# A change to a kernel

A Trainium2 kernel in raw Bass. Each change is traced through the code before it is run; then its result is given, and at the end why.

## The inputs

From the reference program:

~~~python
kernel_name = 'mk_macaron_d1_jaxref_r4_4d12ae'
~~~

The reference program's inputs, by name, type and shape:

~~~text
L0_attn_x: float32 [8, 1024, 256]
L0_attn_maa_x: float32 [256]
L0_attn_maa_w: float32 [256]
L0_attn_maa_k: float32 [256]
L0_attn_maa_v: float32 [256]
L0_attn_maa_r: float32 [256]
L0_attn_maa_g: float32 [256]
L0_attn_maa_w1: float32 [256, 160]
L0_attn_maa_w2: float32 [5, 32, 256]
L0_attn_Wr: float32 [256, 256]
L0_attn_Wk: float32 [256, 256]
L0_attn_Wv: float32 [256, 256]
L0_attn_Wo: float32 [256, 256]
L0_attn_gate_w1: float32 [256, 64]
L0_attn_gate_w2: float32 [64, 256]
L0_attn_time_decay: float32 [256]
L0_attn_decay_w1: float32 [256, 64]
L0_attn_decay_w2: float32 [64, 256]
L0_attn_u: float32 [4, 64]
L0_attn_ln_g: float32 [256]
L0_attn_ln_b: float32 [256]
L0_ffn_router_w: float32 [16, 256]
L0_ffn_router_b: float32 [16]
L0_ffn_w1: float32 [16, 256, 1024]
L0_ffn_b1: float32 [16, 1024]
L0_ffn_w2: float32 [16, 1024, 256]
L0_ffn_b2: float32 [16, 256]
~~~

## The kernel

This version passes the check below. Parts that the changes do not touch are left out, as marked.

~~~python
import concourse.bass as bass
from concourse import mybir
from contextlib import ExitStack
F32 = mybir.dt.float32
F32R = mybir.dt.float32r
U32 = mybir.dt.uint32
ALU = mybir.AluOpType
ACT = mybir.ActivationFunctionType
AX = mybir.AxisListType
P = 128
T = 8192
SEQ = 1024
D = 256
DC = D // P
E = 16
TOPK = 2
# ... lines 17 to 19 left out
NT = T // P
GQ = 4
NG = NT // GQ
GT = GQ * P
BS = 256
NB = CAP // BS
H = 4
N = 64
LEVELS = 7
# ... lines 29 to 48 left out
    def __init__(self, eng, sem, base=0):
        self.eng, self.sem, self.base, self.n = eng, sem, base, 0
# ... lines 51 to 96 left out
        def sb(name, shape, dt=F32):
            return ctx.enter_context(nc.sbuf_tensor(f"{tag}r_{name}", shape, dt))
        def ps(name, shape):
            return ctx.enter_context(nc.psum_tensor(f"{tag}r_{name}", shape, F32))
        def sem(name):
            return S.sem(f"{tag}_{name}")
        RING = 4
        XRING = 8
        xin = [sb(f"xin{u}", [P, GQ, D]) for u in range(XRING)]
        row = [sb(f"row{u}", [P, GQ, ROW]) for u in range(RING)]
# ... lines 107 to 134 left out
        scattered = [sem(f"scattered{u}") for u in range(RING)]
# ... lines 136 to 150 left out
        tiles = lambda g: slice(g * GQ, (g + 1) * GQ)
# ... lines 152 to 302 left out
                def prefix(g):
                    u = g % 2
                    pe.wait_ge(counts_ready, g + 1)
                    pe.wait_ge(seen_ready, g + 1)
                    pe.matmul(pC[u][:, :, :], S.before[:, :], cnt[u][:, :, :], start=True, stop=False)
                    for j in range(GQ - 1):
                        pe.matmul(pC[u][:, j + 1:, :], S.ones[:, :],
                                  cnt[u][:, j:j + 1, :].to_broadcast([P, GQ - 1 - j, E]), start=False, stop=False)
                    pe.matmul(pC[u][:, :, :], S.ones[:, :], seen[u][:, :].unsqueeze(1).to_broadcast([P, GQ, E]),
                              start=False, stop=True).then_inc(prefix_ready, 1)
# ... lines 313 to 339 left out
                def normalise(g):
                    u = g % 2
                    act.wait_ge(shift_ready, g + 1)
                    if g >= RING:
                        act.wait_ge(scattered[g % RING], g // RING * (16 * GQ * TOPK))
                    for q in range(GQ):
                        t = act.activation(row[g % RING][:, q, 0:D], xin[g % XRING][:, q, :], ACT.Identity,
                                           bias=shift[u][:, q:q + 1], scale=rstd[u][:, q:q + 1])
                    t.then_inc(xn_ready, 1)
# ... lines 349 to 383 left out
def experts(nc, S, tag):
    with ExitStack() as ctx:
        def sb(name, shape, dt=F32):
            return ctx.enter_context(nc.sbuf_tensor(f"{tag}e_{name}", shape, dt))
        def ps(name, shape):
            return ctx.enter_context(nc.psum_tensor(f"{tag}e_{name}", shape, F32))
        def sem(name):
            return S.sem(f"{tag}_{name}")
# ... lines 392 to 395 left out
        UNITS = CAP // BS
# ... lines 397 to 409 left out
        to = [sb(f"to{m}", [P, 2], U32) for m in range(UNITS)]
# ... lines 411 to 420 left out
        turned = sem("turned")
# ... lines 422 to 453 left out
        with nc.Block() as block:
# ... lines 455 to 634 left out
            def _(dve):
# ... lines 636 to 639 left out
                def split_x(i, u, m):
# ... lines 641 to 643 left out
                    ts = slice(m % 2 * BS, m % 2 * BS + BS)
# ... lines 645 to 665 left out
                def out(i, u, m):
# ... lines 667 to 677 left out
                    dve.tensor_tensor(ob[m][:, :, :], pO[:, banks, D:2 * D],
                                      b2[u][:, :].unsqueeze(1).to_broadcast([P, 2, D]), ALU.add).then_inc(out_part, 1)
                    dve.wait_ge(out_part, n + 1)
                    dve.tensor_tensor(ob[m][:, :, :], pO[:, banks, 0:D], ob[m][:, :, :],
                                      ALU.add).then_inc(out_ready, 1)
# ... lines 683 to 717 left out
def mix_and_route(nc, S):
    with ExitStack() as ctx:
        def sb(name, shape, dt=F32):
# ... lines 721 to 727 stand in the diff
        mv = sb("mv", [P, GQ, 2])
        rstd = [sb(f"rstd{u}", [P, GQ]) for u in range(2)]
        shift = [sb(f"shift{u}", [P, GQ]) for u in range(2)]
        xT = [sb(f"xT{u}", [P, DC, GT + 1]) for u in range(2)]
# ... lines 732 to 743 stand in the diff
        RP = [sb(f"RP{u}", [P, DC, GT]) for u in range(2)]
        KS = [sb(f"KS{u}", [P, DC, GT]) for u in range(2)]
        RU = sb("RU", [P, DC, GT])
        V = [sb(f"V{u}", [P, GQ, D]) for u in range(2)]
        G = [sb(f"G{u}", [P, GQ, D]) for u in range(2)]
        A = sb("A", [P, 2 * 2 * GQ, N])
        Af = sb("Af", [P, 2 * 2 * GQ, P])
        KR = sb("KR", [P, GQ, D])
        xn = KR
# ... lines 753 to 759 stand in the diff
        minus_half = sb("minus_half", [P, GQ * H])
        rvar = sb("rvar", [P, GQ * H])
        row = [sb(f"row{u}", [P, GQ, ROW]) for u in range(RING)]
        sidx = [sb(f"sidx{u}", [P, GQ, TOPK], U32) for u in range(RING)]
# ... lines 764 to 786 left out
        ch = sb("ch", [P, 8, DC])
        maa_w1 = sb("maa_w1", [P, DC, P + N])
        maa_w2 = sb("maa_w2", [P, D])
        maa_w2r = sb("maa_w2r", [N, D])
        Wr, Wk, Wv, Wo = (sb(n, [P, DC, D]) for n in ("Wr", "Wk", "Wv", "Wo"))
# ... lines 792 to 794 left out
        dgw2 = sb("dgw2", [P, D])
        ln_g = sb("ln_g", [P, D])
        ln_b = sb("ln_b", [P, D])
        PP = ctx.enter_context(nc.psum_tensor("m_PP", [P, 2, GT], F32))
# ... lines 799 to 803 left out
        STRIPS = [0, 4, 1, 2]
        REST = 3
# ... lines 806 to 815 left out
        x_loaded = [sem(f"x_loaded{u}") for u in range(XIN)]
        x_stored = [sem(f"x_stored{u}") for u in range(XOUT)]
# ... lines 818 to 824 left out
        rate_ready, w_ready, tot_done, rp_done, ks_done = (
            sem(n) for n in ("rate_ready", "w_ready", "tot_done", "rp_done", "ks_done"))
        prod_ready, prod_used, af_ready, av_done = (sem(n) for n in ("prod_ready", "prod_used", "af_ready", "av_done"))
        state_done, y_ready, gates_ready, yg_ready, yr_ready = (
            sem(n) for n in ("state_done", "y_ready", "gates_ready", "yg_ready", "yr_ready"))
        pt_full, pt_free = sem("pt_full"), sem("pt_free")
        full = [sem(f"full{k}") for k in range(NBK)]
        free = [sem(f"free{k}") for k in range(NBK)]
        rshift_ready, rown_ready, row_ready, dif_ready, ex_ready, counts_ready, seen_ready = (
            sem(n) for n in ("rshift_ready", "rown_ready", "row_ready", "dif_ready", "ex_ready", "counts_ready",
# ... lines 835 to 837 left out
        scattered = [sem(f"scattered{u}") for u in range(RING)]
        in_grp, out_grp = (S.acc[a][0:T, :].rearrange("(g q p) d -> g p q d", p=P, q=GQ) for a in "ab")
        STEPS = range(-2, NG + 3)
        live = lambda g: 0 <= g < NG
        tiles = lambda g: slice(g * GQ, (g + 1) * GQ)
        KRT, IN, ROUTE, YG = "KRT", "IN", "ROUTE", "YG"
        turns, fills, roots, turn_of = {}, {}, {}, [0] * NBK
        for s in STEPS:
            for name, g in ((KRT, s - 1), (ROUTE, s - 2), (IN, s + 2), (YG, s - 1)):
                if live(g):
                    turns[name, g] = len(turns)
# ... lines 849 to 862 stand in the diff
                    turn_of[k] += 1
        def hold(eng, s, n):
            if n > 0:
                eng.wait_ge(s, n)
        def bank(name, g):
            return B[fills[name, g][0]]
        def filled(eng, name, g):
            if live(g):
                k, n = fills[name, g]
                eng.wait_ge(full[k], n + 1)
        def drained(eng, name, g):
            if live(g):
                k, n = fills[name, g]
                eng.wait_ge(free[k], n + 1)
        def drains(ins, name, g):
            ins.then_inc(free[fills[name, g][0]], 1)
        def turned(eng, name, g):
            if live(g):
                eng.wait_ge(pt_full, turns[name, g] + 1)
# ... lines 882 to 885 left out
            return g // 2 * 14 + g % 2 * 8
# ... lines 887 to 893 stand in the diff
        flat = lambda t: t[:, :, :].rearrange("p c t -> p (c t)")
# ... lines 895 to 898 left out
        with nc.Block() as block:
            @block.sync
            def _(sp):
                def load(g):
                    if live(g):
                        drained(sp, "O1", g - XIN)
                        sp.dma_start(xin[g % XIN][:, :, :], in_grp[g]).then_inc(x_loaded[g % XIN], 16)
                for g in range(3):
                    load(g)
                for dst, src in loads:
                    sp.dma_start(dst, src).then_inc(weights_loaded, 16)
# ... lines 910 to 912 left out
                for g in range(NG):
                    drained(sp, "O0", g)
                    drained(sp, "O1", g)
                    sp.dma_start(out_grp[g], xout[g % XOUT][:, :, :]).then_inc(x_stored[g % XOUT], 16)
                    load(g + XIN)
                for u in range(XOUT):
                    sp.wait_ge(x_stored[u], len(range(u, NG, XOUT)) * 16)
            @block.vector
            def _(dve):
# ... lines 922 to 932 left out
                def norm_in(g):
                    dve.wait_ge(x_loaded[g % XIN], g // XIN * 16 + 16)
# ... lines 935 to 953 left out
                def centre_wv():
# ... lines 955 to 960 left out
                    dve.tensor_tensor(by_head, by_head, wv_mean[:, :].unsqueeze(2).to_broadcast([P, DC * H, N]),
# ... lines 962 to 968 stand in the diff
                    filled(dve, "LG", g - 1)
                    for k in range(DC):
                        dve.scalar_tensor_tensor(out=xxx[:, k, :], in0=xx[:, k, :], scalar=ch[:, 0, k:k + 1],
                                                 in1=x[:, k, 1:GT + 1], op0=ALU.mult,
                                                 op1=ALU.add).then_inc(xxx_ready, 1)
                def mix_in(g, m):
                    f, k = mix_of(m)
                    filled(dve, f"M{m}", g)
                    hold(dve, mixed, g * 10 + m - TMP + 1)
# ... lines 978 to 989 stand in the diff
                        hold(dve, af_ready, g * 3)
                        hold(dve, prod_used, g * 7)
# ... lines 992 to 997 left out
                    to, frm = A[:, :, :], PP[:, :, :].rearrange("p h (a n) -> p (h a) n", n=N)
# ... lines 999 to 1007 left out
                def decay_right(g, l):
                    dve.wait_ge(prod_ready, g * 8 + l + 2)
                    if l == 0:
                        dve.wait_ge(w_ready, g + 1)
# ... lines 1012 to 1041 left out
                    dve.sem_inc(free[fills["U", g][0]], 1)
# ... lines 1043 to 1074 left out
                    drains(dve.tensor_tensor(logit[:, :, :], bank("L", g)[:, 0:GQ * E].rearrange("p (q e) -> p q e", e=E),
                                             S.rb[:, :].unsqueeze(1).to_broadcast([P, GQ, E]), ALU.add), "L", g)
# ... lines 1077 to 1114 left out
                def assign(g):
# ... lines 1116 to 1126 left out
                    if g >= RING:
                        dve.wait_ge(scattered[w], g // RING * (16 * GQ * TOPK))
# ... lines 1129 to 1151 left out
                def factors(g, l):
                    if live(g):
                        decay_right(g, l)
                        decay_left(g, l)
                def keep(g, n):
                    if live(g):
                        take(g, n)
# ... lines 1159 to 1171 stand in the diff
                        masks()
                        centre_wv()
                    factors(L, 1)
# ... lines 1175 to 1207 stand in the diff
                def totals(g):
                    pool.wait_ge(w_ready, g + 1)
                    for l in range(LEVELS):
# ... lines 1211 to 1217 left out
                        to = part_of[l + 1] if l + 1 < LEVELS else whole[g % 2]
                        pool.tensor_tensor(to[:, :], pieces(l)[:, :, 0], pieces(l)[:, :, 1],
                                           ALU.mult).then_inc(tot_done, 1)
                def mix_add(g, m):
                    f, k = mix_of(m)
                    drained(pool, f"M{m}", g)
                    filled(pool, last_use[f], g - 1)
                    pool.tensor_tensor(xf[f][:, k, :], tmp[m % TMP][:, :], xT[g % 2][:, k, 1:GT + 1],
                                       ALU.add).then_inc(mixed, 1)
                def root(g, m_, r_, h_, ready, done, part):
                    pool.wait_ge(ready, g + 1)
                    pool.tensor_scalar(r_[:, :], m_[:, :, 1], 1e-5, None, ALU.add).then_inc(root_part, 1)
# ... lines 1230 to 1234 left out
                def root_in(g):
                    hold(pool, xn_ready, g - 1)
                    root(g, mv, rstd[g % 2], shift[g % 2], mv_ready, shift_ready, roots[IN, g])
                def root_route(g):
                    hold(pool, rown_ready, g)
                    root(g, rmv, rrstd, rshift, rmv_ready, rshift_ready, roots[ROUTE, g])
                def root_spread(g):
# ... lines 1242 to 1254 stand in the diff
                def gate(g):
                    pool.wait_ge(y_ready, g * 2 + 2)
                    pool.wait_ge(gates_ready, g * 2 + 2)
                    pool.tensor_tensor(Y[:, :, :], Y[:, :, :], G[g % 2][:, :, :], ALU.mult).then_inc(yg_ready, 1)
                def scatter(g, qs):
# ... lines 1260 to 1263 left out
                    for q in qs:
                        if g * GQ + q < SLABS:
                            pool.wait_ge(S.emptied["b"][g * GQ + q], 16)
                        for k in range(TOPK):
                            pool.indirect_dma_start(
                                S.slots["b"][:, :], bass.IndirectOffsetOnAxis(ap=sidx[w][:, q, k:k + 1], axis=0),
                                row[w][:, q, :], None, bounds_check=E * CAP - 1,
                                oob_is_err=False).then_inc(scattered[w], 16)
# ... lines 1272 to 1279 left out
                for s in STEPS:
                    if s == -1:
                        pool.wait_ge(weights_loaded, 16 * len(loads))
# ... lines 1283 to 1309 stand in the diff
                    turned(act, name, g)
                    act.copy(to, PT[:, :, :]).then_inc(pt_free, 1)
# ... lines 1312 to 1317 stand in the diff
                    turned(act, IN, g - 1)
                    filled(act, "U", g - 3)
                    for q in range(GQ):
                        t = act.activation(xn[:, q, :], xin[g % XIN][:, q, :], ACT.Identity,
                                           bias=shift[g % 2][:, q:q + 1], scale=rstd[g % 2][:, q:q + 1])
                    t.then_inc(xn_ready, 1)
                def arrived(g):
                    hold(act, mixed, (g - 1) * 10)
                    hold(act, xxx_ready, (g - 1) * 2)
                    if g == 0:
                        act.wait_ge(cleared, 1)
                    if g % 2:
                        untied(act, IN, g - 1)
                        act.copy(xT[1][:, :, 0:1], xT[0][:, :, GT:GT + 1])
                    untie(IN, g, xT[g % 2][:, :, 1:GT + 1])
                def normalise_route(g):
                    w = g % RING
                    act.wait_ge(rshift_ready, g + 1)
                    if g >= RING:
                        act.wait_ge(scattered[w], g // RING * (16 * GQ * TOPK))
# ... lines 1338 to 1341 left out
                def outputs(g):
                    hold(act, yr_ready, g)
                    turned(act, YG, g - 1)
                    for h in range(2):
                        filled(act, f"Y{h}", g)
                        src = bank(f"Y{h}", g)[:, :].rearrange("p (a n) -> p a n", n=N)
                        at = lambda t: heads(t).rearrange("p (a h) n -> p a h n", h=2)[:, :, h, :]
                        act.copy(at(Y), src).then_inc(y_ready, 1)
                        drains(act.activation(at(Y2), src, ACT.Square), f"Y{h}", g)
                def low(g):
# ... lines 1352 to 1364 stand in the diff
                        filled(act, f"K{k}", g)
                        drains(act.copy(KS[g % 2][:, k, :], bank(f"K{k}", g)[:, :]), f"K{k}", g)
                def queries(g):
                    filled(act, "Y1", g - 2)
                    hold(act, prod_ready, (g - 1) * 8 + 1)
                    for k in range(DC):
                        filled(act, f"R{k}", g)
# ... lines 1372 to 1390 stand in the diff
                    act.activation(wl[:, :], wl[:, :], ACT.Exp).then_inc(rate_ready, 1)
                    act.wait_ge(rate_ready, g + 1)
# ... lines 1393 to 1404 stand in the diff
                def shares(g):
                    act.wait_ge(dif_ready, g + 1)
                    act.activation(ex[g % 2][:, :], dif[g % 2][:, :], ACT.Exp).then_inc(ex_ready, 1)
                for s in STEPS:
                    L, F, X, K, R = s, s + 1, s + 2, s - 1, s - 2
                    if s == -1:
                        act.wait_ge(weights_loaded, 16 * len(loads))
                    if live(K):
                        key_rows(K)
                    if live(F):
# ... lines 1415 to 1449 stand in the diff
                    k, n = fills[name, g]
                    hold(pe, free[k], n)
                    return B[k]
                def fills_up(ins, name, g):
                    ins.then_inc(full[fills[name, g][0]], 1)
                def level(g, n):
                    ks, rp = KS[g % 2], RP[g % 2] if n else RU
                    if n == 0:
                        for name in ("K0", "K1", "R0", "R1"):
                            drained(pe, name, g)
# ... lines 1460 to 1466 left out
                    for r in range(2):
                        for q in range(GQ):
                            to = slice((r * GQ + q) * N, (r * GQ + q + 1) * N)
                            for c in range(2 if n < 7 else 1):
                                ts = slice(q * P + c * N, q * P + c * N + N)
                                ss = ts if n < 7 else slice(q * P + N, q * P + P)
                                for h in range(2):
                                    rows = slice(h * N, h * N + N)
# ... lines 1475 to 1488 left out
                def turn_in(g):
                    pe.wait_ge(xn_ready, g + 1)
                    turn(IN, g, lambda q, k: xn[:, q, k * P:(k + 1) * P], by_channel)
# ... lines 1492 to 1494 left out
                def turn_out(g):
                    pe.wait_ge(yr_ready, g + 1)
                    turn(YG, g, lambda q, k: Y2[:, q, k * P:(k + 1) * P], by_channel)
                def updates(g):
                    untied(pe, KRT, g)
                    drained(pe, "V0", g)
                    drained(pe, "V1", g)
# ... lines 1502 to 1509 left out
                def inside(g):
                    pe.wait_ge(af_ready, g * 3 + 3)
                    for h in range(2):
                        b = fill(f"Y{h}", g)
                        for q in range(GQ):
                            for r in range(2):
                                cs = slice(r * P + h * N, r * P + h * N + N)
                                t = pe.matmul(b[:, q * P + r * N:q * P + r * N + N], Af[:, h * 8 + r * GQ + q, :],
                                              V[g % 2][:, q, cs], start=(q == 0 and r == 0), stop=False,
                                              skip_group_check=True)
                    t.then_inc(av_done, 1)
# ... lines 1521 to 1551 stand in the diff
                    b = {name: fill(name, g) for name in ("DW", "GW")}
                    for k in range(DC):
                        for name, w, f, o in (("DW", dw1, 0, 0), ("GW", gw1, 4, N)):
# ... lines 1555 to 1557 left out
                def project(g, name, w, f):
                    pe.wait_ge(mixed, g * 10 + mixes[f])
                    for a in range(DC):
                        b = fill(f"{name}{a}", g)
# ... lines 1562 to 1573 stand in the diff
                        pe.wait_ge(wv_centred, 1)
                    for a in range(2):
                        b = fill(f"V{a}", g)
                        for q in range(2):
                            for k in range(DC):
                                ts = slice((2 * a + q) * P, (2 * a + q + 1) * P)
# ... lines 1580 to 1593 stand in the diff
                        b = fill(f"O{a}", g)
                        for q in range(2):
                            for k in range(DC):
                                ts = slice((2 * a + q) * P, (2 * a + q + 1) * P)
# ... lines 1598 to 1608 left out
                def prefix(g):
                    u = g % 2
                    pe.wait_ge(counts_ready, g + 1)
                    pe.wait_ge(seen_ready, g + 1)
                    b = fill("C", g)[:, 0:GQ * E].rearrange("p (q e) -> p q e", e=E)
                    pe.matmul(b, S.before[:, :], cnt[u][:, :, :], start=True, stop=False)
                    for j in range(GQ - 1):
                        pe.matmul(b[:, j + 1:, :], S.ones[:, :],
                                  cnt[u][:, j:j + 1, :].to_broadcast([P, GQ - 1 - j, E]), start=False, stop=False)
                    fills_up(pe.matmul(b, S.ones[:, :], seen[u][:, :].unsqueeze(1).to_broadcast([P, GQ, E]),
                                       start=False, stop=True), "C", g)
                for s in STEPS:
                    if s == -2:
                        pe.wait_ge(weights_loaded, 16 * len(loads))
                    L, F, X, K, R = s, s + 1, s + 2, s - 1, s - 2
                    if live(L):
                        level(L, 0)
# ... lines 1626 to 1679 stand in the diff
        self.slots, self.acc, self.emptied = {}, {}, {}
    def sem(self, name):
        s = self.nc.alloc_semaphore(name=name)
        self.stage_sems.append(s)
        return s
# ... lines 1685 to 1697 left out
def program(nc, x, rwT, rb, w1, b1T, w2, b2, chvec, maa_w1, maa_w2, Wr, Wk, Wv, Wo, gw1, gw2, dw1, dw2,
            ln_g, ln_b, out):
    with ExitStack() as ctx:
        S = Shared(nc, ctx)
        def sb(name, shape, dt=F32):
            return ctx.enter_context(nc.sbuf_tensor(name, shape, dt))
        S.var_ready = S.sem("var_ready")
        S.rstd_ready = S.sem("rstd_ready")
        S.passed = S.sem("passed")
        S.spare_zeroed = S.sem("spare_zeroed")
        for a in "ab":
            S.emptied[a] = [S.sem(f"emptied_{a}{j}") for j in range(SLABS)]
        S.n_roots = {"a": 0}
        S.x, S.w1, S.w2, S.out = x, w1, w2, out
# ... lines 1712 to 1715 left out
        S.empty = sb("empty", [P, SLABS, ROW])
        S.spare = sb("spare", [P, SLABS], U32)
        S.token = sb("token", [P, NT], U32)
        S.b1 = sb("b1", [P, E * FC])
        S.b2 = b2
        S.rb = sb("rb", [P, E])
        S.rwT = sb("rwT", [P, DC, E])
        S.eps = sb("eps", [P, 2])
        S.ident = sb("ident", [P, P])
        S.before = sb("before", [P, P])
        S.ones = sb("ones", [P, P])
        S.iota_i = sb("iota_i", [P, E], mybir.dt.int32)
        S.iota_f = sb("iota_f", [P, E])
        rows = lambda w: w.rearrange("(c p) n -> p c n", p=P)
        S.loads = [(S.b1[:, :], b1T), (S.rb[:, :], rb.partition_broadcast(P)), (S.rwT[:, :, :], rows(rwT))]
        S.mix_weights = (chvec, rows(maa_w1), maa_w2, [rows(w) for w in (Wr, Wk, Wv, Wo)], rows(gw1), gw2,
                         rows(dw1), dw2, ln_g, ln_b)
# ... lines 1733 to 1775 left out
~~~

## The check

Each version is built for the chip and then run in the instruction-level simulator with its race detector on. The run must end, and the outputs must be finite and agree with the reference within bounds. A version can fail by a data race, a semaphore race, a deadlock, NaN or inf, wrong values, a read of memory that it has not written, or a refusal by the build. The simulator fills memory that was never written with NaN and refuses most reads of bytes that still belong to an earlier tile. The race detector takes semaphore waits and drains, with what follows from them, as order. Queue order serves between TensorE's matmuls and transposes, except in the row-tile case below; on another engine it does not order a compute instruction's write after an earlier compute instruction's read, whatever the distance. It also counts as data races, when nothing orders them, two engines on one PSUM bank and 32-partition quadrant, reads included; two matmuls from different row tiles of one tiling mode into one bank and quadrant; and two Pool instructions in which different Q7 cores both read or both write the same 16 partitions, the cores being counted from each operand's start partition. A wait on an engine's compute instruction covers its earlier compute instructions. Most reads of SBUF or PSUM bytes last written under another tensor's name are refused, padding included.

## Change 1, to the kernel above

~~~diff
--- before.py
+++ after.py
@@ -721,7 +721,7 @@
             return ctx.enter_context(nc.sbuf_tensor(f"m_{name}", shape, dt))
         def sem(name):
             return S.sem(f"m_{name}")
-        XIN, XOUT, RING = 4, 3, 4
+        XIN, XOUT, RING = 4, 3, 3
         xin = [sb(f"xin{u}", [P, GQ, D]) for u in range(XIN)]
         xout = [sb(f"xout{u}", [P, GQ, D]) for u in range(XOUT)]
         st = sb("st", [P, GQ, 6])
@@ -732,12 +732,12 @@
         xx = sb("xx", [P, DC, GT])
         xxx = sb("xxx", [P, DC, GT])
         lora = sb("lora", [P, GT])
-        lorag = sb("lorag", [N, GT])
+        lorag = sb("lorag", [N, GT // 2])
         TMP = 3
         tmp = [sb(f"tmp{j}", [P, GT]) for j in range(TMP)]
         xf = [sb(f"xf{f}", [P, DC, GT]) for f in range(5)]
-        twg = sb("twg", [P, GT])
-        wl = xx[:, :, :].rearrange("p c t -> p (c t)")
+        twg = [sb(f"twg{u}", [P, GT]) for u in range(2)]
+        wl = sb("wl", [P, DC * GT])
         W = sb("W", [P, DC * GT])
         part_of = [W] + [sb(f"tot{l}", [P, DC * GT >> l]) for l in range(1, LEVELS)]
         whole = [sb(f"whole{u}", [P, DC * GQ]) for u in range(2)]
@@ -753,7 +753,7 @@
         St = sb("St", [P, 2 * GQ, 2, N])
         Y = sb("Y", [P, GQ, D])
         Y2 = sb("Y2", [P, GQ, D])
-        Gb = sb("Gb", [P, GQ, D])
+        Gb = KR
         ygT = sb("ygT", [P, DC, GT])
         var = sb("var", [P, GQ * H])
         mvar = sb("mvar", [P, GQ * H])
@@ -849,14 +849,15 @@
             for name, g in ((ROUTE, s - 2), (IN, s + 2)):
                 if live(g):
                     roots[name, g] = 3 * len(roots) + 3
-            order = [("M8", s + 1, 0), ("M9", s + 1, 3), ("DW", s + 1, 1), ("GW", s + 1, 2),
-                     ("U", s - 1, 0), ("K0", s + 1, 3), ("K1", s + 1, 1),
-                     ("Y0", s - 1, 2), ("Y1", s - 1, 3), ("WA", s + 1, 1), ("WB", s + 1, 0),
-                     ("L", s - 2, 1), ("R0", s + 1, 0), ("R1", s + 1, 2),
-                     ("V0", s + 1, 3), ("V1", s + 1, 0), ("C", s - 2, 2),
-                     ("LA", s + 2, 1), ("LG", s + 2, 3),
-                     ("O0", s - 1, 0), ("O1", s - 1, 2), ("G0", s + 1, 1), ("G1", s + 1, 3)]
-            order += [(f"M{m}", s + 2, (0, 2, 1, 3)[m % 4]) for m in range(8)]
+            order = [("DW", s + 1, 0), ("GW", s + 1, 1), ("M4", s + 1, 2), ("M5", s + 1, 3),
+                     ("U", s - 1, 0), ("M6", s + 1, 2), ("M7", s + 1, 3),
+                     ("WA", s + 1, 1), ("G0", s, 2), ("K0", s + 1, 3), ("K1", s + 1, 0),
+                     ("WB", s + 1, 1), ("G1", s, 2), ("Y0", s - 1, 3), ("Y1", s - 1, 0),
+                     ("M8", s + 1, 1), ("M9", s + 1, 2), ("V0", s + 1, 1), ("V1", s + 1, 2),
+                     ("L", s - 2, 3), ("R0", s + 1, 0), ("R1", s + 1, 1),
+                     ("LA", s + 2, 2), ("LG", s + 2, 0), ("C", s - 2, 1),
+                     ("M0", s + 2, 2), ("M1", s + 2, 3), ("O0", s - 1, 0), ("O1", s - 1, 1),
+                     ("M2", s + 2, 2), ("M3", s + 2, 3)]
             for name, g, k in order:
                 if live(g):
                     fills[name, g] = (k, turn_of[k])
@@ -887,7 +888,7 @@
         def chunks(g):
             return GQ if g % 2 == 0 else GQ - 1
         def mix_of(m):
-            return (STRIPS[m % 4], m // 4) if m < 8 else (REST, m - 8)
+            return (STRIPS[m // 4 * 2 + m % 2], m // 2 % 2) if m < 8 else (REST, m - 8)
         last_use = {0: "DW", 4: "GW", 1: "K1", 2: "V1", 3: "R1"}
         mixes = {f: 1 + max(m for m in range(10) if mix_of(m)[0] == f) for f in range(5)}
         heads = lambda t: t[:, :, :].rearrange("p q (h n) -> p (q h) n", n=N)
@@ -962,7 +963,6 @@
                                       ALU.subtract).then_inc(wv_centred, 1)
                 def differences(g):
                     untied(dve, IN, g)
-                    hold(dve, w_ready, g)
                     x = xT[g % 2]
                     c(dve.tensor_tensor(xx[:, :, :], x[:, :, 0:GT], x[:, :, 1:GT + 1], ALU.subtract))
                     c.settle()
@@ -978,12 +978,12 @@
                     drains(dve.scalar_tensor_tensor(out=tmp[m % TMP][:, :], in0=bank(f"M{m}", g)[:, :],
                                                     scalar=ch[:, 1 + f, k:k + 1], in1=xx[:, k, :],
                                                     op0=ALU.add, op1=ALU.mult), f"M{m}", g)
-                def clamp(g):
+                def clamp(g, k):
+                    name = ("WA", "WB")[k]
                     hold(dve, w_ready, g)
-                    for k, name in enumerate(("WA", "WB")):
-                        filled(dve, name, g)
-                        drains(dve.tensor_scalar(wl[:, k * GT:(k + 1) * GT], bank(name, g)[:, :], ch[:, 6, k:k + 1],
-                                                 10.0, ALU.add, ALU.min), name, g)
+                    filled(dve, name, g)
+                    drains(dve.tensor_scalar(wl[:, k * GT:(k + 1) * GT], bank(name, g)[:, :], ch[:, 6, k:k + 1],
+                                             10.0, ALU.add, ALU.min), name, g)
                 def take(g, n):
                     dve.wait_ge(prod_ready, g * 8 + n + 1)
                     if n == 0:
@@ -1159,13 +1159,16 @@
                 for s in STEPS:
                     L, F, X, K, R, Z = s, s + 1, s + 2, s - 1, s - 2, s - 3
                     keep(L, 0)
-                    if live(F):
-                        for m in range(8, 10):
-                            mix_in(F, m)
                     if live(R):
                         norm_route(R)
+                    if live(F):
+                        for m in range(4, 6):
+                            mix_in(F, m)
                     factors(L, 0)
                     keep(L, 1)
+                    if live(F):
+                        for m in range(6, 8):
+                            mix_in(F, m)
                     if live(X):
                         norm_in(X)
                     if s == -2:
@@ -1175,33 +1178,41 @@
                     keep(L, 2)
                     if live(K):
                         state(K)
+                    if live(F):
+                        clamp(F, 0)
                     factors(L, 2)
                     keep(L, 3)
                     if live(F):
-                        clamp(F)
+                        clamp(F, 1)
                     if live(Z):
                         assign(Z)
                     factors(L, 3)
                     keep(L, 4)
-                    if live(R):
-                        choose(R)
+                    if live(F):
+                        for m in range(8, 10):
+                            mix_in(F, m)
+                    if live(X):
+                        differences(X)
                     factors(L, 4)
                     keep(L, 5)
                     if live(K):
                         spread(K)
-                    if live(X):
-                        differences(X)
+                    if live(R):
+                        choose(R)
                     factors(L, 5)
                     keep(L, 6)
                     if live(K):
                         gated(K)
+                    factors(L, 6)
                     if live(R):
                         places(R)
-                    factors(L, 6)
+                    if live(X):
+                        for m in range(2):
+                            mix_in(X, m)
                     if live(K):
                         add_out(K)
                     if live(X):
-                        for m in range(8):
+                        for m in range(2, 4):
                             mix_in(X, m)
             @block.gpsimd
             def _(pool):
@@ -1242,13 +1253,15 @@
                     pool.wait_ge(var_ready, g + 1)
                     hold(pool, yr_ready, g)
                     pool.tensor_tensor(rvar[:, :], mvar[:, :], minus_half[:, :], ALU.pow).then_inc(rvar_ready, 1)
-                def gates(g):
+                def shift_gates(g):
                     drained(pool, "G0", g)
                     drained(pool, "G1", g)
+                    filled(pool, "U", g)
+                    turned(pool, IN, g + 3)
                     hold(pool, yr_ready, g)
-                    hold(pool, yg_ready, g)
                     pool.tensor_tensor(Gb[:, :, :], G[g % 2][:, :, :], ln_b[:, :].unsqueeze(1).to_broadcast([P, GQ, D]),
                                        ALU.mult).then_inc(gates_ready, 1)
+                def scale_gates(g):
                     pool.tensor_tensor(G[g % 2][:, :, :], G[g % 2][:, :, :],
                                        ln_g[:, :].unsqueeze(1).to_broadcast([P, GQ, D]),
                                        ALU.mult).then_inc(gates_ready, 1)
@@ -1283,27 +1296,34 @@
                     L, F, X, K, R, Z = s, s + 1, s + 2, s - 1, s - 2, s - 3
                     if live(L):
                         totals(L)
+                    if live(R):
+                        root_route(R)
+                    if live(F):
+                        for m in range(4, 6):
+                            mix_add(F, m)
+                    if live(F):
+                        for m in range(6, 8):
+                            mix_add(F, m)
+                    if live(X):
+                        root_in(X)
+                    if live(K):
+                        shift_gates(K)
+                        scale_gates(K)
+                    if live(Z):
+                        scatter(Z, (0, 1))
                     if live(F):
                         for m in range(8, 10):
                             mix_add(F, m)
-                    if live(R):
-                        root_route(R)
-                    if live(X):
-                        root_in(X)
-                    if live(K):
-                        gates(K)
-                    if live(Z):
-                        scatter(Z, (0, 1))
                     if live(K):
                         gate(K)
                         root_spread(K)
                     if live(Z):
                         scatter(Z, (2, 3))
                     if live(X):
-                        for m in range(8):
+                        for m in range(4):
                             mix_add(X, m)
                 for u in range(RING):
-                    pool.wait_ge(scattered[u], NG // RING * 16 * GQ * TOPK)
+                    pool.wait_ge(scattered[u], len(range(u, NG, RING)) * 16 * GQ * TOPK)
             @block.scalar
             def _(act):
                 def untie(name, g, to):
@@ -1312,6 +1332,7 @@
                 def key_rows(g):
                     filled(act, "U", g - 1)
                     turned(act, IN, g + 2)
+                    hold(act, yr_ready, g)
                     untie(KRT, g, KR[:, :, :].rearrange("p (a q) d -> p a (q d)", a=2))
                 def normalise(g):
                     act.wait_ge(shift_ready, g + 1)
@@ -1352,13 +1373,13 @@
                     filled(act, "M9", g - 1)
                     for name, to in (("LA", lora[:, :]), ("LG", lorag[:, :])):
                         filled(act, name, g)
-                        drains(act.activation(to, bank(name, g)[0:to.shape[0], :], ACT.Tanh), name, g)
+                        drains(act.activation(to, bank(name, g)[0:to.shape[0], 0:to.shape[1]], ACT.Tanh), name, g)
                 def narrow(g):
-                    filled(act, "WB", g - 1)
-                    filled(act, "G1", g - 1)
+                    filled(act, "WB", g - 2)
+                    filled(act, "G1", g - 2)
                     for name, rows in (("DW", slice(0, N)), ("GW", slice(N, P))):
                         filled(act, name, g)
-                        drains(act.activation(twg[rows, :], bank(name, g)[rows, :], ACT.Tanh), name, g)
+                        drains(act.activation(twg[g % 2][rows, :], bank(name, g)[rows, :], ACT.Tanh), name, g)
                 def keys(g):
                     turned(act, KRT, g - 2)
                     for k in range(DC):
@@ -1372,19 +1393,19 @@
                         act.copy(RP[g % 2][:, k, :], bank(f"R{k}", g)[:, :])
                         drains(act.activation(RU[:, k, :], bank(f"R{k}", g)[:, :], ACT.Identity,
                                               scale=ch[:, 7, k:k + 1]), f"R{k}", g)
-                def rows_out(name, t, g):
-                    for a in range(2):
-                        filled(act, f"{name}{a}", g)
-                        drains(act.copy(t[g % 2][:, 2 * a:2 * a + 2, :],
-                                        bank(f"{name}{a}", g)[:, :].rearrange("p (q d) -> p q d", d=D)),
-                               f"{name}{a}", g)
+                def rows_out(name, a, t, g):
+                    filled(act, f"{name}{a}", g)
+                    drains(act.copy(t[g % 2][:, 2 * a:2 * a + 2, :],
+                                    bank(f"{name}{a}", g)[:, :].rearrange("p (q d) -> p q d", d=D)),
+                           f"{name}{a}", g)
                 def values(g):
                     hold(act, av_done, g - 1)
                     filled(act, "U", g - 2)
-                    rows_out("V", V, g)
-                def gates(g):
+                    for a in range(2):
+                        rows_out("V", a, V, g)
+                def gates(g, a):
                     hold(act, yg_ready, g - 1)
-                    rows_out("G", G, g)
+                    rows_out("G", a, G, g)
                 def decays(g):
                     drained(act, "WA", g)
                     drained(act, "WB", g)
@@ -1393,12 +1414,13 @@
                     for s in (rp_done, ks_done, tot_done):
                         hold(act, s, (g - 1) * 7 + 1)
                     act.activation(W[:, :], wl[:, :], ACT.Exp, scale=-1.0).then_inc(w_ready, 1)
-                def assemble(g):
+                def assemble_left(g):
                     act.wait_ge(prod_ready, g * 8 + 8)
                     hold(act, av_done, g)
                     if g == 0:
                         act.wait_ge(cleared, 1)
                     act.copy(Af[0:N, :, N:P], PP[0:N, :, :].rearrange("p h (a n) -> p (h a) n", n=N)).then_inc(af_ready, 1)
+                def assemble(g):
                     act.wait_ge(prod_used, g * 7 + 7)
                     act.copy(Af[0:N, :, 0:N], A[0:N, :, :]).then_inc(af_ready, 1)
                     act.copy(Af[N:P, :, N:P], A[N:P, :, :]).then_inc(af_ready, 1)
@@ -1415,35 +1437,38 @@
                         narrow(F)
                     if live(R):
                         normalise_route(R)
+                    if live(L):
+                        gates(L, 0)
                     if live(F):
                         keys(F)
+                    if live(X):
+                        normalise(X)
                     if live(R):
                         filled(act, "O1", K - 1)
                         untie(ROUTE, R, xTr[:, :, :])
+                    if live(L):
+                        gates(L, 1)
                     if live(X):
-                        normalise(X)
+                        arrived(X)
                     if live(F):
                         decays(F)
                     if live(K):
                         outputs(K)
                     if live(F):
+                        values(F)
                         queries(F)
-                    if live(X):
-                        arrived(X)
                     if live(R):
                         shares(R)
-                    if live(F):
-                        values(F)
                     if live(X):
                         low(X)
+                    if live(L):
+                        assemble_left(L)
                     if live(K):
                         filled(act, "O1", K - 1)
                         filled(act, "L", R)
                         untie(YG, K, ygT[:, :, :])
                     if live(L):
                         assemble(L)
-                    if live(F):
-                        gates(F)
             @block.tensor
             def _(pe):
                 def fill(name, g):
@@ -1521,31 +1546,47 @@
                 def across(g):
                     pe.wait_ge(rp_done, g * 7 + 7)
                     hold(pe, state_done, states(g) + 2 * (GQ - 1))
-                    for h in range(2):
-                        rows = slice(h * N, h * N + N)
-                        for q in range(GQ):
-                            for r in range(2):
+                    for q in range(GQ):
+                        for r in range(2):
+                            for h in range(2):
+                                rows = slice(h * N, h * N + N)
                                 t = pe.matmul(bank(f"Y{h}", g)[:, q * P + r * N:q * P + r * N + N],
                                               RP[g % 2][rows, r, q * P:(q + 1) * P], St[rows, g % 2 * GQ + q, r, :],
                                               start=False, stop=(q == GQ - 1 and r == 1), skip_group_check=True)
-                        fills_up(t, f"Y{h}", g)
+                                if q == GQ - 1 and r == 1:
+                                    fills_up(t, f"Y{h}", g)
                 def low(g):
                     pe.wait_ge(xxx_ready, g * 2 + 2)
-                    for name, o, n in (("LA", 0, P), ("LG", P, N)):
-                        b = fill(name, g)
-                        for k in range(DC):
-                            t = pe.matmul(b[0:n, :], maa_w1[:, k, o:o + n], xxx[:, k, :], start=(k == 0), stop=(k == 1))
-                        fills_up(t, name, g)
+                    b = fill("LA", g)
+                    for k in range(DC):
+                        t = pe.matmul(b[:, :], maa_w1[:, k, 0:P], xxx[:, k, :], start=(k == 0), stop=(k == 1))
+                    fills_up(t, "LA", g)
+                    b = fill("LG", g)
+                    for k in range(DC):
+                        for a in range(2):
+                            t = pe.matmul(b[32 * a:32 * a + 32, 0:GT // 2], maa_w1[:, k, P + 32 * a:P + 32 * a + 32],
+                                          xxx[:, k, a * GT // 2:(a + 1) * GT // 2], start=(k == 0), stop=(k == 1),
+                                          tile_position=(0, 32 * a), skip_group_check=True)
+                    fills_up(t, "LG", g)
                 def mixes_of(g, ms):
+                    drained(pe, "LA", g)
                     for m in ms:
                         f, k = mix_of(m)
-                        j = m % 4 if m < 8 else m - 8
-                        drained(pe, "LA" if m < 8 else "LG", g)
+                        j = STRIPS.index(f)
                         b = fill(f"M{m}", g)
-                        src, w = (lora, maa_w2) if m < 8 else (lorag, maa_w2r)
-                        fills_up(pe.matmul(b[:, :], w[32 * j:32 * j + 32, k * P:(k + 1) * P],
-                                           src[32 * j:32 * j + 32, :], start=True, stop=True,
+                        fills_up(pe.matmul(b[:, :], maa_w2[32 * j:32 * j + 32, k * P:(k + 1) * P],
+                                           lora[32 * j:32 * j + 32, :], start=True, stop=True,
                                            tile_position=(32 * j, 0)), f"M{m}", g)
+                def mixes_of_rest(g):
+                    drained(pe, "LG", g)
+                    for a in range(2):
+                        for k in range(DC):
+                            j = k ^ a
+                            b = bank(f"M{8 + k}", g) if a else fill(f"M{8 + k}", g)
+                            t = pe.matmul(b[:, j * GT // 2:(j + 1) * GT // 2], maa_w2r[32 * j:32 * j + 32, k * P:(k + 1) * P],
+                                          lorag[32 * j:32 * j + 32, :], start=True, stop=True, tile_position=(32 * j, 0))
+                            if a:
+                                fills_up(t, f"M{8 + k}", g)
                 def narrow(g):
                     pe.wait_ge(mixed, g * 10 + mixes[0])
                     pe.wait_ge(mixed, g * 10 + mixes[4])
@@ -1562,12 +1603,12 @@
                         for k in range(DC):
                             t = pe.matmul(b[:, :], w[:, k, a * P:(a + 1) * P], xf[f][:, k, :], start=(k == 0), stop=(k == 1))
                         fills_up(t, f"{name}{a}", g)
-                def rates(g):
+                def rate(g, k):
+                    name = ("WA", "WB")[k]
                     drained(pe, "DW", g)
-                    for k, name in enumerate(("WA", "WB")):
-                        b = fill(name, g)
-                        fills_up(pe.matmul(b[:, :], dgw2[0:N, k * P:(k + 1) * P], twg[0:N, :], start=True, stop=True),
-                                 name, g)
+                    b = fill(name, g)
+                    fills_up(pe.matmul(b[:, :], dgw2[0:N, k * P:(k + 1) * P], twg[g % 2][0:N, :], start=True, stop=True),
+                             name, g)
                 def values(g):
                     pe.wait_ge(mixed, g * 10 + mixes[2])
                     if g == 0:
@@ -1580,14 +1621,13 @@
                                 t = pe.matmul(b[:, q * D:(q + 1) * D], xf[2][:, k, ts], Wv[:, k, :],
                                               start=(k == 0), stop=(k == 1))
                         fills_up(t, f"V{a}", g)
-                def gates(g):
+                def gates(g, a):
                     drained(pe, "GW", g)
-                    for a in range(2):
-                        b = fill(f"G{a}", g)
-                        for q in range(2):
-                            ts = slice((2 * a + q) * P, (2 * a + q + 1) * P)
-                            t = pe.matmul(b[:, q * D:(q + 1) * D], twg[N:P, ts], dgw2[N:P, :], start=True, stop=True)
-                        fills_up(t, f"G{a}", g)
+                    b = fill(f"G{a}", g)
+                    for q in range(2):
+                        ts = slice((2 * a + q) * P, (2 * a + q + 1) * P)
+                        t = pe.matmul(b[:, q * D:(q + 1) * D], twg[g % 2][N:P, ts], dgw2[N:P, :], start=True, stop=True)
+                    fills_up(t, f"G{a}", g)
                 def output(g):
                     untied(pe, YG, g)
                     for a in range(2):
@@ -1626,54 +1666,62 @@
                     if live(K):
                         turn_keys(K)
                     if live(F):
-                        mixes_of(F, range(8, 10))
                         narrow(F)
+                        mixes_of(F, range(4, 6))
                     if live(L):
                         level(L, 1)
                     if live(K):
                         updates(K)
                     if live(F):
-                        project(F, "K", Wk, 1)
+                        mixes_of(F, range(6, 8))
                     if live(L):
                         level(L, 2)
-                    if live(K):
-                        inside(K)
                     if live(F):
-                        rates(F)
+                        rate(F, 0)
+                    if live(L):
+                        gates(L, 0)
+                    if live(F):
+                        project(F, "K", Wk, 1)
                     if live(R):
                         turn_route(R)
                     if live(L):
                         level(L, 3)
+                    if live(F):
+                        rate(F, 1)
+                    if live(L):
+                        gates(L, 1)
+                    if live(X):
+                        turn_in(X)
+                    if live(K):
+                        inside(K)
+                    if live(L):
+                        level(L, 4)
                     if live(K):
                         across(K)
+                    if live(F):
+                        mixes_of_rest(F)
+                        values(F)
+                    if live(L):
+                        level(L, 5)
                     if live(R):
                         logits(R)
-                    if live(L):
-                        level(L, 4)
                     if live(F):
                         project(F, "R", Wr, 3)
-                    if live(X):
-                        turn_in(X)
-                    if live(L):
-                        level(L, 5)
-                    if live(F):
-                        values(F)
-                    if live(R):
-                        prefix(R)
                     if live(L):
                         level(L, 6)
                     if live(X):
                         low(X)
+                    if live(R):
+                        prefix(R)
+                    if live(L):
+                        level(L, 7)
+                    if live(X):
+                        mixes_of(X, range(0, 2))
                     if live(K):
                         turn_out(K)
-                    if live(L):
-                        level(L, 7)
-                    if live(K):
                         output(K)
-                    if live(F):
-                        gates(F)
                     if live(X):
-                        mixes_of(X, range(8))
+                        mixes_of(X, range(2, 4))
 class Shared:
     def __init__(self, nc, ctx):
         self.nc, self.ctx, self.stage_sems = nc, ctx, []
~~~

### Trace

1. Hunks in order.
- `RING` 4 to 3: `row`, `sidx`, `scattered`.
- `lorag` becomes `[N, GT // 2]`; `twg` doubled; `wl` gets its own tensor.
- `Gb = KR`, already shared with `xn`.
- `order`: new fill order and banks 0 to 3.
- `mix_of`: new map from m to (f, k).
- `differences` loses `hold(dve, w_ready, g)`.
- `clamp` split per k; DVE schedule reordered.
- Pool `gates` split into `shift_gates` and `scale_gates`, waits changed; Pool schedule; final `scattered` wait.
- `key_rows` gains `hold(act, yr_ready, g)`.
- ACT `low` reads `0:to.shape[1]` columns; `narrow` uses `twg[g % 2]`; `rows_out` and `gates` per half; `assemble_left` split; ACT schedule.
- PE `across` loop order; `low` LG layout; `mixes_of`, new `mixes_of_rest`; `rate`, `gates` per half; PE schedule.

2. `mix_of`. With `STRIPS = [0, 4, 1, 2]`: m=0..7 give (0,0), (4,0), (0,1), (4,1), (1,0), (2,0), (1,1), (2,1); m=8,9 give (3,0), (3,1). So `mixes` = {0:3, 4:4, 1:7, 2:8, 3:10}. Pool adds m=0..3 of g in step g-2 and m=4..9 in step g-1, so `mixed` still counts g*10+m+1 in order. `j = STRIPS.index(f)` gives strips 0,1,0,1,2,3,2,3, each matching its f. The map is consistent.

3. LG producer, before the change. `b[0:n, :]` with n=64, `maa_w1[:, k, P:P+N]`, all 512 tokens of `xxx`. `lorag` held 64 low-rank columns for all 512 tokens. The consumer took `j = m - 8`, `k = m - 8`:
- M8 = `maa_w2r[0:32, 0:128]` against `lorag[0:32, :]`.
- M9 = `maa_w2r[32:64, 128:256]` against `lorag[32:64, :]`.

Each output half contracts over only 32 rows for the single stream f=3. That works only if rows 0:32 and 32:64 of `lorag` hold the same rank-32 strip, duplicated so that two row tiles run together. Independent strips per channel half would not form one low-rank mix of the same kind as m<8, where a 32-row strip serves both k. The loads of `maa_w1` and `maa_w2r` are left out.

4. LG producer, after the change. For a=0: out `b[0:32, 0:256]`, weights `maa_w1[:, k, 128:160]`, tokens 0:256. For a=1: out `b[32:64, 0:256]`, weights 160:192, tokens 256:512. The two groups are open together in one bank, each with `start=(k == 0)`. They sit in quadrants 0 and 1. The Trainium skill, PSUM — Partial Sum Buffer, states that a first matmul clears bits only in the quadrants it writes, that groups in different quadrants of a bank are independent, and that column tiles may share a bank. ACT reads `[0:64, 0:256]`, exactly the bytes written.

5. LG consumer, `mixes_of_rest`, j = k ^ a:
- (a0,k0): j=0, M8 columns 0:256, `maa_w2r[0:32, 0:128]`.
- (a0,k1): j=1, M9 columns 256:512, `maa_w2r[32:64, 128:256]`.
- (a1,k0): j=1, M8 columns 256:512, `maa_w2r[32:64, 0:128]`.
- (a1,k1): j=0, M9 columns 0:256, `maa_w2r[0:32, 128:256]`.

Tokens line up: strip j holds token half j. All four blocks of the `[N, D]` tile are now read. Whether the off-diagonal blocks are loaded is decided in lines left out.

6. Banks in `mixes_of_rest`. M8 is bank 1 and M9 is bank 2. Is the second write into bank 1 ordered after the first? The first has `tile_position=(0, 0)` with 32 rows and 128 output partitions. The third matmul has `tile_position=(32, 0)`, the same 32-row tiling, into the same bank and all four quadrants. Between them stands only the matmul into bank 2. For a=1 the line is `bank(f"M{8 + k}", g)`, a plain lookup with no wait. The a=0 matmuls carry no increment, since `fills_up` runs only `if a`. No semaphore or drain separates them.

The same PSUM page states that different row tiles cannot access one bank at once and that software must synchronise them. Disjoint columns do not help, and the check gives queue order no weight across row tiles. Bank 2 has the same pair: tile 32, then tile 0. In the earlier code each M bank took one matmul per fill, and `hold(pe, free[k], n)` ordered each new fill. This is a data race in the check's terms, met first at s=-1 with F=0.

7. Can the run stop before s=-1 reaches that call? In step s=-2 (X=0) the fills are LA bank 2, LG bank 0, M0 bank 2, M1 bank 3, M2 bank 2, M3 bank 3.
- PE `turn_in(0)` needs `normalise(0)`, which needs `root_in(0)` and `norm_in(0)`. All of these come first on their queues.
- `low(0)` needs `differences(0)`, which needs `arrived(0)`. `mixes_of` waits for LA drained by ACT `low(0)`. DVE `mix_in` 0..3 drains in the same order as PE fills.
- `mix_in(0,3)` holds `mixed` at 1, which Pool's `mix_add(0,0)` supplies.

In s=-1 the PE order is DW0, GW1, M4 2, M5 3, M6 2, M7 3, WA1, K0 3, K1 0, WB1, then M8 1 and M9 2. This matches `order` per bank. `mix_in(0,4)` needs `mixed` ≥ 2, and `mix_in(0,6)` needs ≥ 4; both were met in s=-2. `fill("M8")` waits for WB drained by `clamp(0,1)`, which DVE issues before `mix_in(0,8)`. `turn_in(1)` needs `normalise(1)`, which ACT issues after `keys(0)`, and K0 and K1 are filled earlier on PE. No cycle arises up to the faulty call.

8. `across`. With h innermost, row tile 0 writes only Y0 (bank 3) and row tile 64 writes only Y1 (bank 0). Each bank keeps one row tile, and each `fills_up` sits on the last write to its bank. The preceding `inside` uses full 128-row operands, a different tiling mode.

9. `Gb = KR`. `shift_gates(g)` runs in step g+1.
- `filled(pool, "U", g)` covers the reads of KR by `updates(g)`.
- `turned(pool, IN, g + 3)` covers the transposes of `xn` for X = g+3.
- The next writer is `key_rows(g+1)`, with `hold(act, yr_ready, g+1)`; `normalise(g+4)` follows it on ACT.
- The reader `gated` is left out.
- `scale_gates` writes `G` right after `shift_gates` reads it on Pool with no wait, the same pair as before with the same partitions.

10. `wl` and `twg`. `differences` no longer shares bytes with `wl`, so the dropped wait is not needed. `clamp` keeps `hold(dve, w_ready, g)`. `twg[g % 2]` is rewritten after WB and G1 of g-2 are filled, and those are its last readers.

11. `RING = 3`, NG=16. Slot 0 takes 6 groups and slots 1 and 2 take 5, so the final waits are 768, 640 and 640. `normalise_route(3)` waits for 128 on slot 0, which `scatter(0)` supplies in step 3, two steps earlier.

12. Space per partition. Added: `wl` 4096 B and `twg` 2048 B. Removed: `Gb` 4096 B, `lorag` 1024 B, one `row` and one `sidx`. The total shrinks.

13. Weighing. The row-tile pair in `mixes_of_rest` is unordered on every schedule and is reached at s=-1, before the KR sharing matters. An unwritten read of `maa_w2r` in the same call ranks below it, because it depends on unseen loads. The forecast is a PSUM bank data race between row tiles 0 and 32 on banks 1 and 2.

Verdict before the run: it fails with a data race (chance of passing: 22 in 100).

### Result

The version failed with a data race.

~~~text
PsumBankConflict: PSUM bank conflict (core 0): PE WRITE(m_B1) and the earlier PE WRITE(m_B1) both use PSUM bank 5, partitions 0-31, and nothing orders them: the earlier instruction is PE instruction #5561 and engine PE is only synchronized with PE instructions through #5552. PSUM collision: two Tensor Engine matmuls from different row tiles (stationary operands at SBUF partitions 0 and 32, tiling mode 32x128) write the same PSUM bank quadrant (partitions 0-127 and 0-127) without ordering. The PE array runs different row tiles of one tiling mode concurrently; on trn2 this is NRT error 1004 (PSUM_COLLISION) at 4 or more fp32 columns per matmul and silently wrong sums at 1-2 columns.
Prior Instruction I-15249 :  PE Matmult wait:S[m_free1]>=3 out=[dt.float32@m_B1_set:[[512, 128], [1, 256]]] in=[dt.float32@m_lorag_set:[[256, 32], [1, 256]], dt.float32@m_maa_w2r_set:[[256, 32], [1, 128]]] start_tensor_calc=True stop_tensor_calc=True tile_size=(32, 128) tile_position=(0, 0) 
Current Instruction I-15252 :  PE Matmult out=[dt.float32@m_B1_set+256:[[512, 128], [1, 256]]] in=[dt.float32@m_lorag_set+8192:[[256, 32], [1, 256]], dt.float32@m_maa_w2r_set+8192:[[256, 32], [1, 128]]] start_tensor_calc=True stop_tensor_calc=True tile_size=(32, 128) tile_position=(32, 0)  update:S[m_full1]++1
~~~

## Trying a fix

Step 6 of the trace found this fault. I-15249 is its first matmul (a0,k0), at `tile_position=(0, 0)`; I-15252 is its third (a1,k0), at (32, 0). Both write `m_B1`, PSUM bank 5. PE is synchronized only through #5552, before #5561. The repair needs a completion wait between the passes.

~~~diff
--- before.py
+++ after.py
@@ -816,4 +816,5 @@
         x_loaded = [sem(f"x_loaded{u}") for u in range(XIN)]
         x_stored = [sem(f"x_stored{u}") for u in range(XOUT)]
+        rest_half = sem("rest_half")
         weights_loaded = sem("weights_loaded")
         iotas = sem("iotas")
@@ -964,4 +965,5 @@
                 def differences(g):
                     untied(dve, IN, g)
+                    drained(dve, "M9", g - 1)
                     x = xT[g % 2]
                     c(dve.tensor_tensor(xx[:, :, :], x[:, :, 0:GT], x[:, :, 1:GT + 1], ALU.subtract))
@@ -1581,4 +1583,6 @@
                     drained(pe, "LG", g)
                     for a in range(2):
+                        if a:
+                            pe.wait_ge(rest_half, g + 1)
                         for k in range(DC):
                             j = k ^ a
@@ -1588,4 +1592,6 @@
                             if a:
                                 fills_up(t, f"M{8 + k}", g)
+                            elif k:
+                                t.then_inc(rest_half, 1)
                 def narrow(g):
                     pe.wait_ge(mixed, g * 10 + mixes[0])
~~~

The second matmul's increment covers the first, so both banks are ordered before their row tiles swap; `RING` at 3 offsets the new semaphore. `drained(dve, "M9", g - 1)` also guards `xx`: `turn_in(X)` now precedes `project(F, "R", Wr, 3)`, so `untied` no longer covers the reads of `mix_in(F, 9)`. Neither wait can close a cycle, each being on an earlier instruction of its own queue. Left-out loads of `maa_w2r` and the reuse of `KR` remain the risks. Chance of passing: 68 in 100.

The patched version passed the check.

The passing run confirms that `rest_half` orders the two passes; the patched version was not run on a chip. It cures the fault. It keeps the pairing of two row tiles within each pass. It also makes (a1,k0) wait for (a0,k1), which the rule does not ask: the two use different banks and the same row tile. `drained(dve, "M9", g - 1)` was not tested alone, so the race on `xx` stays unproven. Nothing further to mend shows in the printed lines.

## Why change 1 failed

The deciding rule is from the Trainium skill, PSUM — Partial Sum Buffer: different row tiles may not use one bank at the same time, and software must order them. Before the change each M fill took a single matmul behind `hold(pe, free[k], n)`, so row tiles never met within a fill. M9 has the mirrored pair, which the run did not report. A chip could be harmed: each of these matmuls writes 256 columns, which is wide enough for the reported collision error if the two meet in the bank.

For `xx` the rule is the check's: off TensorE, queue order does not order a compute instruction's write after an earlier compute instruction's read.

The trace in hindsight. Step 6 decided it, naming the pair and the trip; its bank 1 is `B[1]` of the kernel's own list.

Step 10 looks only at `wl` when it says "so the dropped wait is not needed", and misses the reads of `xx`. `w_ready` follows `clamp`, which earlier followed `mix_in(F, 8..9)` on DVE, so the wait also ordered the write of `xx` after those reads. In the new order `differences(X)` directly follows them, and no printed wait covers them: likely a second race, which the run did not report. Keeping the dropped wait would not have covered them either, since `clamp(F, 1)` now comes before those reads. In the patched version `drained(dve, "M9", g - 1)` waits for `mix_in(F, 9)` and so for both reads.

Steps 3 and 5 rested on left-out loads. The patched version keeps all four `maa_w2r` block reads and passes, so the suspected unwritten read does not occur in the simulator. Step 9 leaned on the unseen `gated`; the sharing of `KR` is unchanged in the patched version and passed.

To carry over. When matmuls from different row tiles of one tiling mode write one PSUM bank and quadrant, list the tile and bank of each and look for a semaphore wait or a drain that orders the later one after the earlier one's completion, directly or through other engines. Disjoint columns and queue order do not separate row tiles.
